# A change to a kernel

A Trainium2 kernel in raw Bass. Each change is traced through the code before it is run; then its result is given, and at the end why.

## The inputs

From the reference program:

~~~python
kernel_name = 'mk_flamingo_gated_d2_seqx_r4_6bc519'
~~~

The reference program's inputs, by name, type and shape:

~~~text
x: float32 [8, 512, 256]
ctx_1024: float32 [8, 512, 256]
fside_BxSx4_0: float32 [8, 512, 4]
g_xattn: float32 [2]
g_ffn: float32 [2]
L0_xattn_Wq: float32 [1024, 256]
L0_xattn_bq: float32 [1024]
L0_xattn_Wk: float32 [1024, 256]
L0_xattn_bk: float32 [1024]
L0_xattn_Wv: float32 [1024, 256]
L0_xattn_bv: float32 [1024]
L0_xattn_Wo: float32 [256, 1024]
L0_xattn_bo: float32 [256]
L0_xattn_Wg: float32 [16, 16]
L0_xattn_bg: float32 [16]
L0_ffn_in_proj_w: float32 [768, 256]
L0_ffn_in_proj_b: float32 [768]
L0_ffn_out_proj_w: float32 [256, 256]
L0_ffn_out_proj_b: float32 [256]
L0_ffn_ln1_g: float32 [256]
L0_ffn_ln1_b: float32 [256]
L0_ffn_ln2_g: float32 [256]
L0_ffn_ln2_b: float32 [256]
L0_ffn_wg: float32 [256, 8]
L0_ffn_w1: float32 [8, 256, 1024]
L0_ffn_b1: float32 [8, 1024]
L0_ffn_w2: float32 [8, 1024, 256]
L0_ffn_b2: float32 [8, 256]
L1_xattn_WQ: float32 [256, 256]
L1_xattn_bQ: float32 [256]
L1_xattn_WK: float32 [256, 256]
L1_xattn_bK: float32 [256]
L1_xattn_WV: float32 [256, 256]
L1_xattn_bV: float32 [256]
L1_xattn_Wl: float32 [256, 2048]
L1_xattn_bl: float32 [256]
L1_ffn_W_fc: float32 [1024, 256]
L1_ffn_W_proj: float32 [256, 1024]
~~~

## The kernel

This version passes the check below. Parts that the changes do not touch are left out, as marked.

~~~python
import math
from contextlib import ExitStack, contextmanager
import numpy as np
import concourse.bass as bass
from concourse import mybir
F32 = mybir.dt.float32
F16 = mybir.dt.float16
ALU = mybir.AluOpType
ACT = mybir.ActivationFunctionType
AXIS_X = mybir.AxisListType.X
P = 128
B, S, D = 8, 512, 256
C = D // P
T = B * S
H0, DK = 16, 64
PAIRS = H0 // 2
HG = H0 // 4
QB = S // P
NT = S // 32
KT = S // P
HM, DM = 4, 64
E, FF = 8, 1024
CAP = T // E
WAVE = 1000.0
TURN = 6.283185
ROUND = 12582912.0
WSCALE = 64.0
CLIP = 1e-6
EPS = 1e-5
MASKED = -1e30
SEP = 9
class Mark:
    def __init__(self, sem, value, order=0):
        self.sem, self.value, self.order = sem, value, order
def latest(marks):
    by_sem = {}
    for m in marks:
        if m is not None and (m.sem not in by_sem or by_sem[m.sem].order < m.order):
            by_sem[m.sem] = m
    return by_sem.values()
class Counter:
    def __init__(self, nc, name, table, prime=0):
        self.name, self.sem, self.table = name, nc.alloc_semaphore(name), table
        self.base, self.k, self.frames = prime, 0, []
        self.total = 0
    def enter(self, loop, i):
        per = self.table["per"].get((loop, self.name), 1)
        self.frames.append((loop, self.base, self.k, per, self.total))
        self.base, self.k = (self.base + self.k) + i * per if per else self.base + self.k, 0
    def leave(self, rounds):
        loop, base, k, _, _ = self.frames.pop()
        per = self.table["new_per"][(loop, self.name)] = self.k
        self.base, self.k = base, k + rounds * per
    def mark(self, ins, name=None, step=1):
        ins.then_inc(self.sem, step)
        self.k += step
        self.total += step
        if name is not None:
            self.table["new_names"][(self.name, name)] = self.k
        return Mark(self.sem, self.base + self.k, self.total)
    def now(self):
        return Mark(self.sem, self.base + self.k, self.total)
    def before(self, name):
        per, entered = self.frames[-1][3:]
        k = self.table["names"].get((self.name, name), 1) - per
        return Mark(self.sem, self.base + k, entered + k)
class Engine:
    def __init__(self, nc, name, eng, table, prime):
        self.e = eng
        self.count = Counter(nc, name, table, prime)
        if prime:
            eng.sem_inc(self.count.sem, prime)
    def wait(self, *marks):
        for m in latest(marks):
            self.e.wait_ge(m.sem, m.value)
    def __call__(self, ins_of, *marks, name=None):
        self.wait(*marks)
        return self.count.mark(ins_of(self.e), name)
def build(nc, table, io):
    o = io.__getitem__
    PRIME = 1200
# ... lines 82 to 85 left out
    dmas = {}
    def dma_counter(name):
        if name not in dmas:
            dmas[name] = Counter(nc, "dma_" + name, table)
            assert not loops, name
        return dmas[name]
    loops = []
    @contextmanager
    def loop(name, n):
        with nc.Fori(0, n) as i:
            loops.append(name)
            every = [pe.count, act.count, dve.count, pool.count, *dmas.values()]
            for c in every:
                c.enter(name, i)
            yield i
            for c in every:
                c.leave(n)
            loops.pop()
    def load(name, dst, src, *marks, eng=None):
        q = eng or nc.sync
        for m in latest(marks):
            q.wait_ge(m.sem, m.value)
        return dma_counter(name).mark(q.dma_start(dst, src), step=16)
    for name in ("const", "wx", "x", "xres", "ctx", "x1out", "z", "w1", "w2", "b1", "wb", "x1in0", "x1in1", "ctx10", "ctx11",
                 "out0", "out1"):
        dma_counter(name)
    def barrier():
        nc.all_engine_barrier()
    def sb(ctx, name, shape, dt=F32):
        return ctx.enter_context(nc.sbuf_tensor(name, shape, dt))
    x1_dram = nc.dram_tensor("x1_scratch", (B, C, P, S), F32, kind="Internal").ap()
    with ExitStack() as top:
        bank = [top.enter_context(nc.psum_tensor(f"bank{i}", [P, 512], F32)) for i in range(8)]
        ident = sb(top, "ident", [P, P])
# ... lines 120 to 124 left out
        def col(name, c=0):
            k = COLS.index((name, c))
            return cols[:, k:k + 1]
# ... lines 128 to 135 left out
        def matmul(out, pairs, *marks, name=None):
            pe.wait(*marks)
            for n, (lhsT, rhs) in enumerate(pairs):
                last = nc.tensor.matmul(out, lhsT, rhs, start=(n == 0), stop=(n == len(pairs) - 1))
            return pe.count.mark(last, name)
        def interleave(*streams):
            left = list(streams)
            while left:
                for pair in list(left):
                    for _ in range(pair[1]):
                        if next(pair[0], left) is left:
                            left.remove(pair)
                            break
        def layernorm(src, dst, sq, std, mean_ps, var_ps, ready, free, scale=None, shift=None,
                      shaped=lambda a: a):
            out = []
            for _ in layernorm_steps(src, dst, sq, std, mean_ps, var_ps, ready, free, scale, shift, shaped, out):
                pass
            return out
        def layernorm_steps(src, dst, sq, std, mean_ps, var_ps, ready, free, scale=None, shift=None,
                            shaped=lambda a: a, out=None):
            m_mean = matmul(mean_ps, [(ones_mean[:, :], src(c)) for c in range(C)], *ready, *free)
            yield
            m_sq = []
            for c in range(C):
                m_c = dve(lambda e: e.tensor_tensor(shaped(dst(c)), src(c), shaped(mean_ps), ALU.subtract), m_mean)
                m_sq.append(act(lambda e: e.activation(sq[:, c, :], dst(c), ACT.Square), m_c))
            yield
            m_var = matmul(var_ps, [(ones_mean[:, :], sq[:, c, :]) for c in range(C)], m_sq[-1])
            m_std = act(lambda e: e.activation(std[:, :], var_ps, ACT.Sqrt, bias=eps_col[:, 0:1]), m_var)
            yield
            m_r = dve(lambda e: e.reciprocal(std[:, :], std[:, :]), m_std)
            for c in range(C):
                m = dve(lambda e: e.tensor_tensor(dst(c), dst(c), std[:, :], ALU.mult), m_r)
                if scale is not None:
                    m = dve(lambda e: e.tensor_scalar(dst(c), dst(c), scale(c), shift(c), ALU.mult, ALU.add), m)
                out.append(m)
            yield
        with ExitStack() as ctx:
# ... lines 175 to 190 left out
            xres = sb(ctx, "xres", [P, C, S])
# ... lines 192 to 243 left out
            def load_next(b):
                load("x", xin[:, :, :], o("xT")[bass.ds(b, 1)].rearrange("o c p s -> p (o c) s"))
                load("x", box[:, :], o("boxT")[bass.ds(b, 1)].rearrange("o k s -> (o k) s"))
                load("ctx", cin[:, :, :], o("ctxT")[bass.ds(b, 1)].rearrange("o c p s -> p (o c) s"))
            def keys(banks):
                for i in range(PAIRS):
                    k = banks[i % 2]
                    m = matmul(bank[k][:, :], [(wk[:, c, i * P:(i + 1) * P], cin[:, c, :]) for c in range(C)],
                               dmas["ctx"].now(), bank_free[k])
                    bank_free[k] = act(lambda e: e.activation(kT[:, i, :], bank[k][:, :], ACT.Identity,
                                                              bias=col("bk", i)), m)
                    yield
            def values_by_key(banks):
                for i in range(2 * KT):
                    kt, n, k = i // 2, i % 2, banks[i % 2]
                    m = matmul(bank[k][:, :], [(cin[:, c, kt * P:(kt + 1) * P], wv[:, c, n * 512:(n + 1) * 512])
                                               for c in range(C)], dmas["ctx"].now(), bank_free[k])
                    bank_free[k] = act(lambda e: e.activation(vv[:, kt, n * 512:(n + 1) * 512], bank[k][:, :],
                                                              ACT.Copy), m)
                    yield
            def queries(banks, heads_read):
                m_xn = []
                yield from layernorm_steps(lambda c: xin[:, c, :], lambda c: xn[:, c, :], lnsq, std,
                                           bank[banks[0]][:, :], bank[banks[1]][:, :], [dmas["x"].now()],
                                           [bank_free[k] for k in banks], out=m_xn)
                for i in range(PAIRS):
                    k = banks[i % 2]
                    m = matmul(bank[k][:, :], [(wq[:, c, i * P:(i + 1) * P], xn[:, c, :]) for c in range(C)],
                               *m_xn, bank_free[k])
                    bank_free[k] = dve(lambda e: e.tensor_scalar(qT[:, i, :], bank[k][:, :], col("bq", i),
                                                                 DK ** -0.5, ALU.add, ALU.mult), m, *heads_read)
                    yield
# ... lines 276 to 287 left out
                def clip(j0):
                    for j in range(j0, j0 + 4):
                        m = act(lambda e: e.activation(feat32[:, j, 0, :], rb, ACT.Abs, bias=cen_b[:, 0, j:j + 1]))
                        m = dve(lambda e: e.tensor_scalar(feat32[:, j, 0, :], feat32[:, j, 0, :],
                                                          cen_b[:, 1, j:j + 1], 1e-3, ALU.mult, ALU.max), m)
                    return m
                def wrap(j0, m):
                    quad = slice(j0, j0 + 4)
                    m = dve(lambda e: e.tensor_scalar(feat32[:, quad, 0, :], feat32[:, quad, 0, :],
                                                      col("pix_freq"), None, ALU.mult), m)
                    m = dve(lambda e: e.tensor_scalar(feat32[:, quad, 1, :], feat32[:, quad, 0, :],
                                                      ROUND, -ROUND, ALU.add, ALU.add), m)
                    return dve(lambda e: e.tensor_tensor(feat32[:, quad, 0, :], feat32[:, quad, 0, :],
                                                         feat32[:, quad, 1, :], ALU.subtract), m)
# ... lines 302 to 376 left out
            def block_diagonals(g, q, *marks):
                s = g % 2
                act.wait(*marks)
                for h in range(2):
                    rows = slice(64 * h, 64 * h + 64)
                    src = qT[rows, 2 * g:2 * g + 2, bass.ds(q * P, P)].rearrange("p a (j i) -> p a j i", i=32)
                    act(lambda e: e.activation(qbd[rows, s, :, :, 32 * h:32 * h + 32], src, ACT.Copy))
                for h in range(4):
                    rows = slice(32 * h, 32 * h + 32)
                    src = sepA[rows, g, bass.ds(q * P, P)].rearrange("p (j i) -> p j i", i=32)
                    m = act(lambda e: e.activation(abd[rows, s, :, 32 * h:32 * h + 32], src, ACT.Copy))
                return m
            def transition(done, b):
                read = []
                last = project_out(done, read) if done is not None else iter(())
                next(last, None)
                interleave((features(b, [4, 5]), 2), (keys([2, 3]), 1), (last, 1), (values_by_key([4, 5]), 1),
                           (queries([6, 7], read), 1))
                block_diagonals(0, 0, dve.count.now())
                if done is not None:
                    m = dmas["x1out"].now()
                    nc.sync.wait_ge(m.sem, m.value)
                barrier()
            def attention_tiles():
                with loop("qblock", QB) as q:
                    NTILE = HG * QB
# ... lines 403 to 407 left out
                    def finish_tile(t):
                        s = t % 2
                        free = m_TR[t - 2] if t >= 2 else pe.count.before(f"tr{t + 14}")
                        m_stt[t] = dve(lambda e: e.scalar_tensor_tensor(
                            pb[:, s, :], Gb[s][:, :], CLIP * WSCALE, eb[:, s, :], ALU.max, ALU.mult,
                            accum_out=small[:, s, 0:1]), m_G[t], m_exp[t], free, name=f"stt{t}")
                        m = dve(lambda e: e.reciprocal(small[:, s, 1:2], small[:, s, 0:1]), m_stt[t])
                        m_P[t] = dve(lambda e: e.tensor_scalar(pb[:, s, :], pb[:, s, :], small[:, s, 1:2], None,
                                                               ALU.mult), m, name=f"P{t}")
                    def transpose_tile(t):
                        s, g, j = t % 2, t // QB, t % QB
                        free = m_ev[t - 2] if t >= 2 else act.count.before(f"ev{t + 14}")
                        pe.wait(m_P[t], free)
                        for kt in range(KT):
                            last = nc.tensor.transpose(Tb[s][:, kt * P:(kt + 1) * P],
# ... lines 423 to 425 left out
                        m_ev[t] = act(lambda e: e.activation(
                            ptT[:, g % 2, :, :, 32 * j:32 * j + 32],
                            Tb[s][:, :].rearrange("p (k h i) -> p k h i", k=KT, h=4), ACT.Copy),
                            m_TR[t], free, name=f"ev{t}")
                    def values(g):
                        out = Ob[g % 2]
                        pe.wait(m_ev[QB * g + QB - 1], m_ov.get(g - 2) or dve.count.before(f"ov{g + 2}"))
                        for a in range(2):
                            for kt in range(KT):
                                for h in range(2):
                                    hh = 2 * a + h
                                    last = nc.tensor.matmul(
                                        out[64 * h:64 * h + 64, a * P:(a + 1) * P],
                                        vv[:, kt, (4 * g + hh) * DK:(4 * g + hh + 1) * DK],
                                        ptT[:, g % 2, kt, hh, :], start=(kt == 0), stop=(kt == KT - 1))
                        m_pv[g] = pe.count.mark(last, f"pv{g}")
                        for a in range(2):
                            m_ov[g] = dve(lambda e: e.tensor_scalar(
                                qT[:, 2 * g + a, bass.ds(q * P, P)], out[:, a * P:(a + 1) * P],
                                col("bv", 2 * g + a), None, ALU.add), m_pv[g], name=f"ov{g}" if a else None)
                    for t in range(NTILE):
                        s, g, j = t % 2, t // QB, t % QB
                        if j == 0:
                            pe.wait(m_bd[g])
                        pe.wait(m_exp[t - 2] if t >= 2 else act.count.before(f"exp{t + 14}"))
                        for a in range(2):
                            last = nc.tensor.matmul(Sb[s][64 * a:64 * a + 64, :], qbd[:, g % 2, a, j, :],
                                                    kT[:, 2 * g + a, :], start=True, stop=True)
                        m_S[t] = pe.count.mark(last, f"S{t}")
                        grp = q * QB + j
                        pe.wait(m_stt[t - 2] if t >= 2 else dve.count.before(f"stt{t + 14}"))
                        nc.tensor.matmul(Gb[s][:, :], abd[:, g % 2, j, :], sepB[:, :], start=True, stop=False)
                        for f in range(2):
# ... lines 459 to 491 left out
            def attention():
                attention_tiles()
                barrier()
            def tiles_of(b, more):
                load("xres", xres[:, :, :], o("xT")[bass.ds(b, 1)].rearrange("o c p s -> p (o c) s"))
                if more:
                    load_next(b + 1)
                attention()
# ... lines 500 to 505 left out
            for _ in project_out(B - 1, []):
                pass
            nc.sync.wait_ge(dmas["x1out"].now().sem, dmas["x1out"].now().value)
            barrier()
        with ExitStack() as outer:
            y1T = sb(outer, "y1T", [P, C, T])
# ... lines 512 to 514 left out
            b12 = sb(outer, "b12", [E, D])
            with ExitStack() as ctx:
                w_in = sb(ctx, "w_in", [P, C, 3 * D])
                w_out = sb(ctx, "w_out", [P, C, D])
                mask = sb(ctx, "mask", [P, P])
                zin = sb(ctx, "zin", [P, C, B, 64])
                z = sb(ctx, "z", [P, C, 512])
                sq = sb(ctx, "sq", [P, C, 512])
                std = sb(ctx, "stdb", [P, 512])
                qk = sb(ctx, "qk", [P, 4, 4, P])
                vt = sb(ctx, "vt", [P, 4, D])
                sm = sb(ctx, "sm", [P, 2, HM, P])
                pt = sb(ctx, "pt", [P, 2, HM, P])
                stat = sb(ctx, "stat", [P, 2, 3, HM])
                oT = sb(ctx, "oT", [P, C, 512])
                yb = sb(ctx, "yb", [P, C, 512])
                w1e = sb(ctx, "w1e", [P, FF // P, D])
                w2e = sb(ctx, "w2e", [P, FF // P, D])
                b1e = sb(ctx, "b1e", [P, FF // P, E])
                load("wb", w_in[:, :, :], o("in_wT").rearrange("(c p) n -> p c n", p=P))
                load("wb", w_out[:, :, :], o("out_wT").rearrange("(c p) n -> p c n", p=P))
                load("wb", mask[:, :], o("mask"))
                load("wb", b12[:, :], o("b2"))
                barrier()
                with loop("experts", E) as x:
                    barrier()
                    a = load("w1", w1e[:, :, :], o("w1T")[bass.ds(x, 1)].rearrange("o (k p) d -> p (o k) d", p=P))
                    c_ = load("w2", w2e[:, :, :], o("w2")[bass.ds(x, 1)].rearrange("o (k p) d -> p (o k) d", p=P))
                    d_ = load("b1", b1e[:, :, :], o("b1x")[bass.ds(x, 1)].rearrange("o p k e -> p (o k) e"))
                    for c in range(C):
                        m = matmul(bank[c][:, 0:D], [(w1e[:, k, c * P:(c + 1) * P], w2e[:, k, :])
                                                     for k in range(FF // P)], a, c_)
                        act(lambda e: e.activation(w12[:, bass.ds(x, 1), c, :].rearrange("p o d -> p (o d)"),
                                                   bank[c][:, 0:D], ACT.Copy), m)
                    m = matmul(bank[2][0:E, 0:D], [(b1e[:, k, :], w2e[:, k, :]) for k in range(FF // P)], d_)
                    dve(lambda e: e.tensor_tensor(b12[:, :], b12[:, :], bank[2][0:E, 0:D], ALU.add), m,
                        dmas["wb"].now())
                barrier()
                with loop("mha", S // 64) as sblk:
                    barrier()
                    for c in range(C):
                        z_in = load("z", zin[:, c, :, :],
                                    x1_dram[:, c, :, bass.ds(sblk * 64, 64)].rearrange("b p s -> p b s"))
                    m_z = layernorm(lambda c: zin[:, c, :, :].rearrange("p b (t s) -> p t b s", t=4),
                                    lambda c: z[:, c, :], sq, std, bank[0][:, :], bank[1][:, :], [z_in], [],
                                    shaped=lambda a: a.rearrange("p (t b s) -> p t b s", t=4, b=B))
                    free = {}
                    for i in range(4):
                        k = 2 + i % 2
                        m = matmul(bank[k][:, :], [(w_in[:, c, i * P:(i + 1) * P], z[:, c, :]) for c in range(C)],
                                   *m_z, free.get(k))
                        free[k] = dve(lambda e: e.tensor_scalar(
                            qk[:, i, :, :].rearrange("p t n -> p (t n)"), bank[k][:, :], col("b_in", i),
                            DM ** -0.5 if i < 2 else 1.0, ALU.add, ALU.mult), m)
                    for t in range(4):
                        k = 4 + t % 2
                        m = matmul(bank[k][:, 0:D], [(z[:, c, t * P:(t + 1) * P], w_in[:, c, 2 * D:3 * D]) for c in range(C)],
                                   free.get(k))
                        free[k] = act(lambda e: e.activation(vt[:, t, :], bank[k][:, 0:D], ACT.Copy), m)
                    m_q = dve.count.now()
                    m_exp, m_pt, m_tr, m_pv, m_ov, m_sub = {}, {}, {}, {}, {}, {}
                    for t in range(4):
                        s = t % 2
                        pe.wait(m_q, m_sub.get(t - 2), free.get(2 + s), free.get(4 + s))
                        for h in range(HM):
                            rows = slice(64 * (h % 2), 64 * (h % 2) + 64)
                            last = nc.tensor.matmul(bank[s + 4 * (h % 2)][:, (h // 2) * P:(h // 2 + 1) * P],
                                                    qk[rows, h // 2, t, :], qk[rows, 2 + h // 2, t, :],
                                                    start=True, stop=True)
                        m = pe.count.mark(last)
                        for h in range(2):
                            m_sub[t] = dve(lambda e: e.tensor_tensor(
                                sm[:, s, h:HM:2, :],
                                bank[s + 4 * h][:, 0:2 * P].rearrange("p (h k) -> p h k", h=2),
                                mask[:, :].unsqueeze(1).to_broadcast([P, 2, P]), ALU.add), m,
                                m_tr.get(t - 2))
                        m = dve(lambda e: e.tensor_reduce(stat[:, s, 0, :], sm[:, s, :, :], AXIS_X, ALU.max),
# ... lines 592 to 595 left out
                            m_e = act(lambda e: e.activation(sm[:, s, h, :], sm[:, s, h, :], ACT.Exp,
                                                             bias=stat[:, s, 0, h:h + 1],
                                                             accum_out=stat[:, s, 1, h:h + 1]), m)
                        m = dve(lambda e: e.reciprocal(stat[:, s, 2, :], stat[:, s, 1, :]), m_e)
                        for h in range(HM):
                            m_p = dve(lambda e: e.tensor_scalar(sm[:, s, h, :], sm[:, s, h, :],
                                                                stat[:, s, 2, h:h + 1], None, ALU.mult), m)
                        pe.wait(m_p, m_pt.get(t - 2))
                        for h in range(HM):
                            last = nc.tensor.transpose(bank[2 + s][:, h * P:(h + 1) * P], sm[:, s, h, :],
                                                       ident[:, :])
                        m_tr[t] = pe.count.mark(last)
                        m_pt[t] = act(lambda e: e.activation(
                            pt[:, s, :, :], bank[2 + s][:, :].rearrange("p (h k) -> p h k", h=HM), ACT.Copy),
                            m_tr[t], m_pv.get(t - 2))
                        pe.wait(m_pt[t], m_ov.get(t - 2))
                        for h in range(HM):
                            last = nc.tensor.matmul(
                                bank[6 + s][64 * (h % 2):64 * (h % 2) + 64, (h // 2) * P:(h // 2 + 1) * P],
                                vt[:, t, h * DM:(h + 1) * DM], pt[:, s, h, :], start=True, stop=True)
                        m_pv[t] = pe.count.mark(last)
                        for c in range(C):
                            m_ov[t] = dve(lambda e: e.tensor_scalar(
                                oT[:, c, t * P:(t + 1) * P], bank[6 + s][:, c * P:(c + 1) * P],
                                col("b_in", 4 + c), None, ALU.add), m_pv[t])
                    for c in range(C):
                        m = matmul(bank[4 + c][:, :], [(w_out[:, i, c * P:(c + 1) * P], oT[:, i, :])
                                                       for i in range(C)], m_ov[3])
                        m_r = dve(lambda e: e.scalar_tensor_tensor(z[:, c, :], bank[4 + c][:, :], col("b_out", c),
                                                                   z[:, c, :], ALU.add, ALU.add), m)
                    layernorm(lambda c: z[:, c, :], lambda c: yb[:, c, :], sq, std, bank[0][:, :],
                              bank[1][:, :], [m_r], [], lambda c: col("ln1_g", c), lambda c: col("ln1_b", c))
                    for c in range(C):
                        y_v = y1T[:, c, :].rearrange("p (b s) -> p b s", b=B)[:, :, bass.ds(sblk * 64, 64)]
                        dve(lambda e: e.tensor_copy(y_v.rearrange("p b (t s) -> p t b s", t=4),
                                                    yb[:, c, :].rearrange("p (t b s) -> p t b s", t=4, b=B)),
                            dve.count.now())
                barrier()
            with ExitStack() as ctx:
                wg = sb(ctx, "wg", [P, C, E])
                tri = sb(ctx, "tri", [P, P])
                ones = sb(ctx, "ones", [P, P])
                rank = sb(ctx, "rank", [P, E])
                ys = sb(ctx, "ys", [P, C, S])
                NTT = T // P
# ... lines 641 to 647 left out
                dve(lambda e: e.memset(ones[:, :], 1.0))
                nc.sync.wait_ge(m_w.sem, m_w.value)
                barrier()
                with loop("logits", B) as b:
                    for c in range(C):
                        m = dve(lambda e: e.tensor_copy(ys[:, c, :], y1T[:, c, bass.ds(b * S, S)]),
                                pe.count.before("lg"), name="ys")
                    pe.wait(m, dve.count.before("lgc"))
                    for t in range(KT):
                        for c in range(C):
# ... lines 658 to 664 left out
                def chain(ins_of):
                    return dve(ins_of, dve.count.now())
# ... lines 667 to 676 left out
                m = act(lambda e: e.activation(wrk[:, :, :], wrk[:, :, :], ACT.Exp), m_hot)
                dve.wait(m)
                chain(lambda e: e.tensor_reduce(top1[:, :, 0], wrk[:, :, :], AXIS_X, ALU.add))
                chain(lambda e: e.reciprocal(top1[:, :, 0], top1[:, :, 0]))
                flat = "p t e -> p (t e)"
                m_in = matmul(bank[0][:, 0:NTT * E], [(tri[:, :], hot[:, :, :].rearrange(flat))], m_hot)
                m_tot = matmul(bank[1][:, 0:NTT * E], [(ones[:, :], hot[:, :, :].rearrange(flat))])
                dve.wait(m_tot)
                chain(lambda e: e.memset(pre[0][:, 0:1, :], 0.0))
                chain(lambda e: e.tensor_copy(pre[0][:, 1:NTT, :].rearrange(flat), bank[1][:, 0:(NTT - 1) * E]))
# ... lines 687 to 700 left out
            with ExitStack() as ctx:
# ... lines 702 to 709 left out
                def flat(a):
                    return a[:, :, :].rearrange("p c s -> p (c s)")
                class Stream:
                    def __init__(self, n):
                        self.n, self.bank = n, bank[4 * n:4 * n + 4]
                        for name, shape in (("xb", [P, C, S]), ("cb", [P, C, S]), ("cs", [P, KT, E]),
                                            ("cT", [E, S]), ("wide", [P, 4, S]), ("yn", [P, C, S]),
                                            ("sq", [P, C, S]), ("std", [P, S]), ("q1", [P, C, S]),
                                            ("k1", [P, C, S]), ("v1", [P, KT, D]), ("st1", [P, 2, 4]),
                                            ("pT1", [P, KT, S]), ("x3", [P, C, S]), ("y", [P, C, S]),
                                            ("mem", [P, C, S])):
                            self.__dict__[name] = sb(ctx, f"{name}_{n}", shape)
                        self.spikes_done = None
# ... lines 723 to 728 left out
                for i, part in enumerate(wl_in):
                    v = part[:, :, :].rearrange("p h (c n) -> p h c n", c=C)
                    m_w = load("wb", v, wl_dram[:, 4 * i:4 * i + 4])
                    wl8 += [v[:, h] for h in range(4)]
                nc.sync.wait_ge(m_w.sem, m_w.value)
                barrier()
                dve(lambda e: e.tensor_tensor(wls[:, :, :], wl8[0], wl8[1], ALU.add))
# ... lines 736 to 738 left out
                barrier()
                def layer1(st, b):
                    xb, cb, cs, cT, yn, sq, std, q1, k1, v1, st1, pT1 = (
                        st.xb, st.cb, st.cs, st.cT, st.yn, st.sq, st.std, st.q1, st.k1, st.v1, st.st1, st.pT1)
# ... lines 743 to 746 left out
                    m = dve(lambda e: e.tensor_copy(cs[:, :, :], coef[:, bass.ds(b * KT, KT), :]))
                    pe.wait(m)
                    for t in range(KT):
                        last = nc.tensor.transpose(bk[0][0:E, t * P:(t + 1) * P], cs[:, t, :], ident[:, :])
# ... lines 751 to 754 left out
                    ye = [st.wide[:, 0:2, :], st.wide[:, 2:4, :]]
                    pe.wait(m_cT)
                    for c in range(C):
                        nc.tensor.matmul(acc[c][:, :], b12[:, c * P:(c + 1) * P], cT[:, :], start=True, stop=False)
                    m_w, m_a = {}, {}
                    yv = [y1T[:, c, bass.ds(b * S, S)] for c in range(C)]
                    def weigh(x):
                        k = x % 2
                        m = matmul(bk[k][:, :], [(ident[0:E, x:x + 1].to_broadcast([E, P]), cT[:, :])], m_w.get(x - 2), m_cT)
                        for c in range(C):
                            m_w[x] = dve(lambda e: e.tensor_tensor(ye[k][:, c, :], yv[c], bk[k][:, :], ALU.mult),
                                         m, m_a.get(x - 2))
                    weigh(0)
                    for x in range(E):
                        if x + 1 < E:
                            weigh(x + 1)
                        pe.wait(m_w[x])
                        for c in range(C):
                            for i in range(C):
# ... lines 774 to 797 left out
                    for _ in layernorm_steps(lambda c: r[:, c, :], lambda c: yn[:, c, :], sq, std, bk[0][:, :],
# ... lines 799 to 801 left out
                        yield
                    dve.wait(x_in)
                    for c in range(C):
                        m = dve(lambda e: e.scalar_tensor_tensor(xb[:, c, :], yn[:, c, :], TF0, xb[:, c, :],
# ... lines 806 to 822 left out
                    def softmax(t):
                        s = t % 2
                        m_S[t] = matmul(bk[s][:, :], [(q1[:, c, t * P:(t + 1) * P], k1[:, c, :])
                                                      for c in range(C)], m_q, m_v, m_e.get(t - 2))
                        m = dve(lambda e: e.tensor_reduce(st1[:, s, 0:1], bk[s][:, :], AXIS_X, ALU.max), m_S[t],
                                m_e.get(t - 2))
                        m = dve(lambda e: e.tensor_scalar(st1[:, s, 1:2], st1[:, s, 0:1], -1.0, None, ALU.mult), m)
                        m_e[t] = act(lambda e: e.activation(p1[:, s, :], bk[s][:, :], ACT.Exp,
                                                            bias=st1[:, s, 1:2], accum_out=st1[:, s, 2:3]),
                                     m, m_tr.get(t - 2))
                    def normalise(t):
                        s = t % 2
                        m = dve(lambda e: e.reciprocal(st1[:, s, 3:4], st1[:, s, 2:3]), m_e[t])
                        m_p[t] = dve(lambda e: e.tensor_scalar(p1[:, s, :], p1[:, s, :], st1[:, s, 3:4], None,
                                                               ALU.mult), m)
                    def turn(t):
                        s = t % 2
                        pe.wait(m_p[t], free[2 + s])
                        for kt in range(KT):
                            last = nc.tensor.transpose(bk[2 + s][:, kt * P:(kt + 1) * P],
                                                       p1[:, s, kt * P:(kt + 1) * P], ident[:, :])
                        m_tr[t] = pe.count.mark(last)
                        m_ev[t] = free[2 + s] = act(lambda e: e.activation(
                            pT1[:, :, t * P:(t + 1) * P],
                            bk[2 + s][:, :].rearrange("p (k i) -> p k i", k=KT), ACT.Copy), m_tr[t])
# ... lines 848 to 877 left out
                    def project(i):
                        pe.wait(m_h[i], free[2], free[3])
                        for c in range(C):
                            last = nc.tensor.matmul(bk[2 + c][:, :], wpr[:, i, c * P:(c + 1) * P], hb[:, i % 4, :],
                                                    start=(i == 0), stop=(i == FF // P - 1))
                        m_pr[i] = pe.count.mark(last)
# ... lines 884 to 895 left out
                    for c in range(C):
                        dve(lambda e: e.tensor_copy(st.y[:, c, :], bk[2 + c][:, :]), m_pr[FF // P - 1])
                def spikes(st, b):
                    y, mem = flat(st.y), flat(st.mem)
                    now = dve.count.now
# ... lines 901 to 915 left out
                def both_spikes(done):
                    for st in streams:
                        yield from spikes(st, 2 * done + st.n)
                def pair(n, done):
                    a, b = (layer1(st, 2 * n + st.n) for st in streams)
                    sp = both_spikes(done) if done is not None else iter(())
                    for _ in range(LAG):
                        next(a)
                        next(sp, None)
                    interleave((a, 1), (b, 1), (sp, 1))
                    for st in streams:
                        if done is not None:
                            nc.sync.wait_ge(st.spikes_done.sem, st.spikes_done.value)
                        st.spikes_done = None
                    barrier()
# ... lines 931 to 935 left out
                for st in streams:
                    nc.sync.wait_ge(st.spikes_done.sem, st.spikes_done.value)
                barrier()
LAG = 8
COLS = [(n, c) for n, k in (("bq", 8), ("bk", 8), ("bv", 8), ("bo", 2), ("b_in", 6), ("b_out", 2),
                            ("ln1_g", 2), ("ln1_b", 2), ("ln2_g", 2), ("ln2_b", 2), ("L1bq", 2), ("L1bk", 2),
                            ("L1bv", 2), ("L1bl", 2), ("pix_freq", 1), ("sep_freq", 1), ("phase1", 1),
                            ("phase2", 1), ("a_high", 1), ("a_low", 1), ("b_high", 1), ("b_low", 1),
                            ("quarter", 1)) for c in range(k)]
def shape_constants():
# ... lines 946 to 948 left out
    const = {"ident": np.eye(P, dtype=f), "fold": (p[:, None] % 32 == p[None, :] % 32).astype(f),
             "tri": (p[:, None] <= p[None, :]).astype(f),
             "rank": np.tile(np.arange(E, 0, -1, dtype=f), (P, 1)),
# ... lines 952 to 955 left out
    col = {}
# ... lines 957 to 975 left out
def kernel(**inputs):
# ... lines 977 to 979 left out
    const, col = shape_constants()
    def chunks(a):
        return a.reshape(-1, P).T
    def features_first(a):
        return np.ascontiguousarray(a.transpose(0, 2, 1)).reshape(B, C, P, S)
# ... lines 985 to 1009 left out
    b1x = np.zeros((E, P, FF // P, E), np.float32)
# ... lines 1011 to 1023 left out
    def program(table):
        nc = bacc.Bacc("TRN2", target_bir_lowering=False, num_devices=1)
        io = {k: nc.dram_tensor("in_" + k, a.shape, mybir.dt.from_np(a.dtype), kind="ExternalInput").ap()
              for k, a in arrays.items()}
        io["out"] = nc.dram_tensor("out_0", (B, C, P, S), F32, kind="ExternalOutput").ap()
        build(nc, table, io)
        return nc
# ... lines 1031 to 1040 left out
~~~

## The check

Each version is built for the chip and then run in the instruction-level simulator with its race detector on. The run must end, and the outputs must be finite and agree with the reference within bounds. A version can fail by a data race, a semaphore race, a deadlock, NaN or inf, wrong values, a read of memory that it has not written, or a refusal by the build. The simulator fills memory that was never written with NaN and refuses most reads of bytes that still belong to an earlier tile.

## Change 1, to the kernel above

~~~diff
--- before.py
+++ after.py
@@ -106,7 +106,7 @@
         for m in latest(marks):
             q.wait_ge(m.sem, m.value)
         return dma_counter(name).mark(q.dma_start(dst, src), step=16)
-    for name in ("const", "wx", "x", "xres", "ctx", "x1out", "z", "w1", "w2", "b1", "wb", "x1in0", "x1in1", "ctx10", "ctx11",
+    for name in ("const", "wx", "x", "xres", "ctx", "x1out", "w1_0", "w1_1", "x1all", "wb", "x1in0", "x1in1", "ctx10", "ctx11",
                  "out0", "out1"):
         dma_counter(name)
     def barrier():
@@ -517,75 +517,87 @@
                 w_in = sb(ctx, "w_in", [P, C, 3 * D])
                 w_out = sb(ctx, "w_out", [P, C, D])
                 mask = sb(ctx, "mask", [P, P])
-                zin = sb(ctx, "zin", [P, C, B, 64])
-                z = sb(ctx, "z", [P, C, 512])
-                sq = sb(ctx, "sq", [P, C, 512])
-                std = sb(ctx, "stdb", [P, 512])
-                qk = sb(ctx, "qk", [P, 4, 4, P])
-                vt = sb(ctx, "vt", [P, 4, D])
-                sm = sb(ctx, "sm", [P, 2, HM, P])
-                pt = sb(ctx, "pt", [P, 2, HM, P])
-                stat = sb(ctx, "stat", [P, 2, 3, HM])
-                oT = sb(ctx, "oT", [P, C, 512])
-                yb = sb(ctx, "yb", [P, C, 512])
-                w1e = sb(ctx, "w1e", [P, FF // P, D])
-                w2e = sb(ctx, "w2e", [P, FF // P, D])
-                b1e = sb(ctx, "b1e", [P, FF // P, E])
                 load("wb", w_in[:, :, :], o("in_wT").rearrange("(c p) n -> p c n", p=P))
                 load("wb", w_out[:, :, :], o("out_wT").rearrange("(c p) n -> p c n", p=P))
                 load("wb", mask[:, :], o("mask"))
-                load("wb", b12[:, :], o("b2"))
-                barrier()
-                with loop("experts", E) as x:
-                    barrier()
-                    a = load("w1", w1e[:, :, :], o("w1T")[bass.ds(x, 1)].rearrange("o (k p) d -> p (o k) d", p=P))
-                    c_ = load("w2", w2e[:, :, :], o("w2")[bass.ds(x, 1)].rearrange("o (k p) d -> p (o k) d", p=P))
-                    d_ = load("b1", b1e[:, :, :], o("b1x")[bass.ds(x, 1)].rearrange("o p k e -> p (o k) e"))
+                m_wb = load("wb", b12[:, :], o("b2"))
+                for c in range(C):
+                    load("x1all", y1T[:, c, :].rearrange("p (b s) -> p b s", b=B),
+                         x1_dram[:, c, :, :].rearrange("b p s -> p b s"))
+                w1e = [sb(ctx, f"w1e{i}", [P, FF // P, D]) for i in range(2)]
+                w2e = [sb(ctx, f"w2e{i}", [P, FF // P, D]) for i in range(2)]
+                b1e = [sb(ctx, f"b1e{i}", [P, FF // P, E]) for i in range(2)]
+                def load_expert(x, i):
+                    load(f"w1_{i}", w1e[i][:, :, :], o("w1T")[bass.ds(x, 1)].rearrange("o (k p) d -> p (o k) d", p=P))
+                    load(f"w1_{i}", w2e[i][:, :, :], o("w2")[bass.ds(x, 1)].rearrange("o (k p) d -> p (o k) d", p=P))
+                    load(f"w1_{i}", b1e[i][:, :, :], o("b1x")[bass.ds(x, 1)].rearrange("o p k e -> p (o k) e"))
+                def expert(x, i, more=True):
+                    pe.wait(dmas[f"w1_{i}"].now())
+                    if more:
+                        load_expert(x + 1, 1 - i)
                     for c in range(C):
-                        m = matmul(bank[c][:, 0:D], [(w1e[:, k, c * P:(c + 1) * P], w2e[:, k, :])
-                                                     for k in range(FF // P)], a, c_)
+                        m = matmul(bank[c][:, 0:D], [(w1e[i][:, k, c * P:(c + 1) * P], w2e[i][:, k, :])
+                                                     for k in range(FF // P)])
                         act(lambda e: e.activation(w12[:, bass.ds(x, 1), c, :].rearrange("p o d -> p (o d)"),
                                                    bank[c][:, 0:D], ACT.Copy), m)
-                    m = matmul(bank[2][0:E, 0:D], [(b1e[:, k, :], w2e[:, k, :]) for k in range(FF // P)], d_)
+                    m = matmul(bank[2][0:E, 0:D], [(b1e[i][:, k, :], w2e[i][:, k, :]) for k in range(FF // P)])
                     dve(lambda e: e.tensor_tensor(b12[:, :], b12[:, :], bank[2][0:E, 0:D], ALU.add), m,
-                        dmas["wb"].now())
-                barrier()
-                with loop("mha", S // 64) as sblk:
+                        dve.count.now())
                     barrier()
-                    for c in range(C):
-                        z_in = load("z", zin[:, c, :, :],
-                                    x1_dram[:, c, :, bass.ds(sblk * 64, 64)].rearrange("b p s -> p b s"))
-                    m_z = layernorm(lambda c: zin[:, c, :, :].rearrange("p b (t s) -> p t b s", t=4),
-                                    lambda c: z[:, c, :], sq, std, bank[0][:, :], bank[1][:, :], [z_in], [],
-                                    shaped=lambda a: a.rearrange("p (t b s) -> p t b s", t=4, b=B))
+                load_expert(0, 0)
+                dve.wait(m_wb)
+                expert(0, 0)
+                with loop("experts", E // 2 - 1) as n:
+                    expert(2 * n + 1, 1)
+                    expert(2 * n + 2, 0)
+                expert(E - 1, 1, False)
+                class Stream:
+                    def __init__(self, n):
+                        self.n, self.bank = n, bank[4 * n:4 * n + 4]
+                        for name, shape in (("z", [P, C, 512]), ("sq", [P, C, 512]), ("std", [P, 512]),
+                                            ("qk", [P, 4, 4, P]),
+                                            ("vt", [P, 4, D]), ("sm", [P, 2, HM, P]), ("pt", [P, 2, HM, P]),
+                                            ("stat", [P, 2, 3, HM]), ("oT", [P, C, 512]), ("yb", [P, C, 512])):
+                            self.__dict__[name] = sb(ctx, f"mha_{name}{n}", shape)
+                mha_streams = []
+                def mha(st, sblk):
+                    z, sq, std, qk, vt, sm, pt, stat, oT, yb = (
+                        st.z, st.sq, st.std, st.qk, st.vt, st.sm, st.pt, st.stat, st.oT, st.yb)
+                    bk = st.bank
+                    place = [y1T[:, c, :].rearrange("p (b s) -> p b s", b=B)[:, :, bass.ds(sblk * 64, 64)]
+                             .rearrange("p b (t s) -> p t b s", t=4) for c in range(C)]
+                    m_z = []
+                    yield from layernorm_steps(
+                        lambda c: place[c], lambda c: z[:, c, :], sq, std, bk[0][:, :], bk[1][:, :], [], [],
+                        shaped=lambda a: a.rearrange("p (t b s) -> p t b s", t=4, b=B), out=m_z)
                     free = {}
                     for i in range(4):
                         k = 2 + i % 2
-                        m = matmul(bank[k][:, :], [(w_in[:, c, i * P:(i + 1) * P], z[:, c, :]) for c in range(C)],
+                        m = matmul(bk[k][:, :], [(w_in[:, c, i * P:(i + 1) * P], z[:, c, :]) for c in range(C)],
                                    *m_z, free.get(k))
-                        free[k] = dve(lambda e: e.tensor_scalar(
-                            qk[:, i, :, :].rearrange("p t n -> p (t n)"), bank[k][:, :], col("b_in", i),
+                        m_q = free[k] = dve(lambda e: e.tensor_scalar(
+                            qk[:, i, :, :].rearrange("p t n -> p (t n)"), bk[k][:, :], col("b_in", i),
                             DM ** -0.5 if i < 2 else 1.0, ALU.add, ALU.mult), m)
-                    for t in range(4):
-                        k = 4 + t % 2
-                        m = matmul(bank[k][:, 0:D], [(z[:, c, t * P:(t + 1) * P], w_in[:, c, 2 * D:3 * D]) for c in range(C)],
-                                   free.get(k))
-                        free[k] = act(lambda e: e.activation(vt[:, t, :], bank[k][:, 0:D], ACT.Copy), m)
-                    m_q = dve.count.now()
-                    m_exp, m_pt, m_tr, m_pv, m_ov, m_sub = {}, {}, {}, {}, {}, {}
-                    for t in range(4):
+                        k = i % 2
+                        m = matmul(bk[k][:, 0:D], [(z[:, c, i * P:(i + 1) * P], w_in[:, c, 2 * D:3 * D])
+                                                   for c in range(C)], free.get(k))
+                        m_v = free[k] = act(lambda e: e.activation(vt[:, i, :], bk[k][:, 0:D], ACT.Copy), m)
+                        yield
+                    m_sm, m_pt, m_tr, m_pv, m_ov, m_sub = {}, {}, {}, {}, {}, {}
+                    def scores(t):
                         s = t % 2
-                        pe.wait(m_q, m_sub.get(t - 2), free.get(2 + s), free.get(4 + s))
+                        pe.wait(m_q, m_sub.get(t - 1), m_v)
                         for h in range(HM):
                             rows = slice(64 * (h % 2), 64 * (h % 2) + 64)
-                            last = nc.tensor.matmul(bank[s + 4 * (h % 2)][:, (h // 2) * P:(h // 2 + 1) * P],
+                            at = (h // 2) * P
+                            last = nc.tensor.matmul(bk[h % 2][:, at:at + P],
                                                     qk[rows, h // 2, t, :], qk[rows, 2 + h // 2, t, :],
                                                     start=True, stop=True)
                         m = pe.count.mark(last)
                         for h in range(2):
                             m_sub[t] = dve(lambda e: e.tensor_tensor(
                                 sm[:, s, h:HM:2, :],
-                                bank[s + 4 * h][:, 0:2 * P].rearrange("p (h k) -> p h k", h=2),
+                                bk[h][:, 0:2 * P].rearrange("p (h k) -> p h k", h=2),
                                 mask[:, :].unsqueeze(1).to_broadcast([P, 2, P]), ALU.add), m,
                                 m_tr.get(t - 2))
                         m = dve(lambda e: e.tensor_reduce(stat[:, s, 0, :], sm[:, s, :, :], AXIS_X, ALU.max),
@@ -596,41 +608,70 @@
                             m_e = act(lambda e: e.activation(sm[:, s, h, :], sm[:, s, h, :], ACT.Exp,
                                                              bias=stat[:, s, 0, h:h + 1],
                                                              accum_out=stat[:, s, 1, h:h + 1]), m)
-                        m = dve(lambda e: e.reciprocal(stat[:, s, 2, :], stat[:, s, 1, :]), m_e)
+                        m_sm[t] = m_e
+                    def normalise(t):
+                        s = t % 2
+                        m = dve(lambda e: e.reciprocal(stat[:, s, 2, :], stat[:, s, 1, :]), m_sm[t])
+                        m_sm[t] = dve(lambda e: e.tensor_tensor(
+                            sm[:, s, :, :], sm[:, s, :, :],
+                            stat[:, s, 2, :].unsqueeze(2).to_broadcast([P, HM, P]), ALU.mult), m)
+                    def turn(t):
+                        s = t % 2
+                        pe.wait(m_sm[t], m_pt.get(t - 1), m_q)
                         for h in range(HM):
-                            m_p = dve(lambda e: e.tensor_scalar(sm[:, s, h, :], sm[:, s, h, :],
-                                                                stat[:, s, 2, h:h + 1], None, ALU.mult), m)
-                        pe.wait(m_p, m_pt.get(t - 2))
-                        for h in range(HM):
-                            last = nc.tensor.transpose(bank[2 + s][:, h * P:(h + 1) * P], sm[:, s, h, :],
-                                                       ident[:, :])
+                            last = nc.tensor.transpose(bk[2][:, h * P:(h + 1) * P], sm[:, s, h, :], ident[:, :])
                         m_tr[t] = pe.count.mark(last)
                         m_pt[t] = act(lambda e: e.activation(
-                            pt[:, s, :, :], bank[2 + s][:, :].rearrange("p (h k) -> p h k", h=HM), ACT.Copy),
+                            pt[:, s, :, :], bk[2][:, :].rearrange("p (h k) -> p h k", h=HM), ACT.Copy),
                             m_tr[t], m_pv.get(t - 2))
-                        pe.wait(m_pt[t], m_ov.get(t - 2))
+                    def values(t):
+                        s = t % 2
+                        pe.wait(m_pt[t], m_ov.get(t - 1))
                         for h in range(HM):
+                            at = (h // 2) * P
                             last = nc.tensor.matmul(
-                                bank[6 + s][64 * (h % 2):64 * (h % 2) + 64, (h // 2) * P:(h // 2 + 1) * P],
+                                bk[3][64 * (h % 2):64 * (h % 2) + 64, at:at + P],
                                 vt[:, t, h * DM:(h + 1) * DM], pt[:, s, h, :], start=True, stop=True)
                         m_pv[t] = pe.count.mark(last)
                         for c in range(C):
                             m_ov[t] = dve(lambda e: e.tensor_scalar(
-                                oT[:, c, t * P:(t + 1) * P], bank[6 + s][:, c * P:(c + 1) * P],
+                                oT[:, c, t * P:(t + 1) * P],
+                                bk[3][:, c * P:(c + 1) * P],
                                 col("b_in", 4 + c), None, ALU.add), m_pv[t])
+                    for t in range(4 + 2):
+                        if t < 4:
+                            scores(t)
+                        if 1 <= t < 5:
+                            normalise(t - 1)
+                            turn(t - 1)
+                        if t >= 2:
+                            values(t - 2)
+                        yield
                     for c in range(C):
-                        m = matmul(bank[4 + c][:, :], [(w_out[:, i, c * P:(c + 1) * P], oT[:, i, :])
-                                                       for i in range(C)], m_ov[3])
-                        m_r = dve(lambda e: e.scalar_tensor_tensor(z[:, c, :], bank[4 + c][:, :], col("b_out", c),
+                        m = matmul(bk[c][:, :], [(w_out[:, i, c * P:(c + 1) * P], oT[:, i, :])
+                                                 for i in range(C)], m_ov[3])
+                        m_r = dve(lambda e: e.scalar_tensor_tensor(z[:, c, :], bk[c][:, :], col("b_out", c),
                                                                    z[:, c, :], ALU.add, ALU.add), m)
-                    layernorm(lambda c: z[:, c, :], lambda c: yb[:, c, :], sq, std, bank[0][:, :],
-                              bank[1][:, :], [m_r], [], lambda c: col("ln1_g", c), lambda c: col("ln1_b", c))
+                    yield
+                    m_y = []
+                    yield from layernorm_steps(
+                        lambda c: z[:, c, :], lambda c: yb[:, c, :], sq, std, bk[2][:, :], bk[3][:, :], [m_r], [],
+                        out=m_y)
                     for c in range(C):
-                        y_v = y1T[:, c, :].rearrange("p (b s) -> p b s", b=B)[:, :, bass.ds(sblk * 64, 64)]
-                        dve(lambda e: e.tensor_copy(y_v.rearrange("p b (t s) -> p t b s", t=4),
-                                                    yb[:, c, :].rearrange("p (t b s) -> p t b s", t=4, b=B)),
-                            dve.count.now())
+                        dve(lambda e: e.tensor_scalar(
+                            place[c], yb[:, c, :].rearrange("p (t b s) -> p t b s", t=4, b=B),
+                            col("ln1_g", c), col("ln1_b", c), ALU.mult, ALU.add), m_y[c])
+                for i in range(2):
+                    mha_streams.append(Stream(i))
+                x1_here = dmas["x1all"].now()
+                nc.sync.wait_ge(x1_here.sem, x1_here.value)
                 barrier()
+                with loop("mha", S // 128) as n:
+                    a, b = (mha(st, 2 * n + st.n) for st in mha_streams)
+                    for _ in range(MHA_LAG):
+                        next(a)
+                    interleave((a, 1), (b, 1))
+                    barrier()
             with ExitStack() as ctx:
                 wg = sb(ctx, "wg", [P, C, E])
                 tri = sb(ctx, "tri", [P, P])
@@ -936,6 +977,7 @@
                 for st in streams:
                     nc.sync.wait_ge(st.spikes_done.sem, st.spikes_done.value)
                 barrier()
+MHA_LAG = 4
 LAG = 8
 COLS = [(n, c) for n, k in (("bq", 8), ("bk", 8), ("bv", 8), ("bo", 2), ("b_in", 6), ("b_out", 2),
                             ("ln1_g", 2), ("ln1_b", 2), ("ln2_g", 2), ("ln2_b", 2), ("L1bq", 2), ("L1bk", 2),
~~~

### Trace

1. Hunks in order.
 - Names hunk: `"z", "w1", "w2", "b1"` leave the DMA counter list; `"w1_0", "w1_1", "x1all"` enter.
 - Phase head: the shared `zin`, `z`, `sq`, `qk` and the rest go. `x1_dram` is loaded whole into `y1T` on `x1all`. The expert buffers `w1e`, `w2e`, `b1e` become pairs.
 - Experts: one peeled, three trips of two, one peeled; each prefetches the next into the other buffer.
 - MHA: two `Stream`s, banks 0-3 and 4-7, run as generators, four trips; `place` reads and rewrites `y1T`.
 - Scores, normalise, turn and values are staggered over six steps. The ln1 affine moves to the final write.
 - `MHA_LAG = 4` is added at module level.

2. Expert indices. `expert(0, 0)` loads expert 1 into buffer 1. In the loop, n=0 runs 1 on buffer 1 (loads 2 into 0) and 2 on buffer 0 (loads 3 into 1). n=1 runs 3 and 4, and n=2 runs 5 and 6, loading 7 into buffer 1. The tail `expert(E - 1, 1, False)` runs 7. All eight occur once and no index passes 7.

3. Do the DMA counts meet their waits? Each load puts three marks of 16 on one counter, 48 in all. Before the loop `w1_0` = 48 and `w1_1` = 48. In trip n the first wait is `w1_1` at 48+48n: 48, 96, 144. Then `load_expert` raises `w1_0`, and the second wait is 48+48n+48: 96, 144, 192. The tail wait is `w1_1` = 48+3*48 = 192, which matches loads 1, 3, 5 and 7. Each wait asks for the full total issued on its semaphore up to then, so a part of those increments alone cannot satisfy it early. `enter` and `leave` give these values, since `per` is 48 for both.

4. Could the prefetch overwrite a buffer still being read, or increment a semaphore that still has an open wait? `load_expert(x + 1, 1 - i)` has no mark. The other buffer was read by expert x-1, whose last PE matmul is waited on by the DVE add into `b12`, followed by `barrier()`. The sync queue issues the new load after that barrier, and PE's wait on the same semaphore also preceded it. ACT's reads of `bank[c]` precede the same barrier, so the next expert's matmuls into banks 0-2 are ordered too.

5. Does the missing barrier after the `wb` loads matter? `m_wb` is the fourth mark on `wb`, covering all four transfers, and `dve.wait(m_wb)` precedes the first `b12` add. PE's later reads of `w_in` and `w_out` follow the barrier at the end of `expert(0, 0)`, which DVE reaches after that wait. Successive `b12` adds carry `dve.count.now()`. Closed.

6. Who fills `y1T` before MHA reads it? Two `x1all` loads, 32 in total; sync waits on `x1_here` and then `barrier()`. The source is complete because sync waits on `x1out` before the previous phase's last barrier. Per c, the destination is `[P, 8, 512]` and the source `p b s` has the same shape. The column for (b, s) is b*512+s, and `place` picks 64 s-values per b, as the old `y_v` did.

7. Space. One stream holds seven 4096-byte tensors, `std` 2048, `qk` 8192 and `stat` 96: 39008 bytes, or 78016 for two. Expert pairs take 33280, `w_in`/`w_out`/`mask` 8704, `y1T` 32768, `w12` 16384 and `b12` 1024: about 170 KB per partition plus small constants. The Trainium skill's SBUF page gives about 208 KiB usable, so the margin is wide, though some outer tensors are left out.

8. First layernorm of a stream. Mean goes to `bk[0]` and variance to `bk[1]`, with no waits for a free bank; at trip start the barrier covers them. `place[c]` has shape [P,4,8,16], like the old `zin` view, and DVE subtracts with a shaped `mean_ps`. The Q/K matmuls wait on `*m_z`, which follows DVE's mean read, and the reciprocal that waited for ACT's read of `var_ps`. So the V matmul into `bk[0]` or `bk[1]`, later on PE, is safe with `free.get(k)` None for i=0 and 1. For i=2 and 3, `free` names the drain of i-2.

9. Scores banks. t=0 waits on `m_q` and `m_v`; `m_v` is the last ACT drain, covering banks 0 and 1. Later t wait on `m_sub.get(t - 1)`, set by the second subtract. Row tile 0 writes `bk[0]` and row tile 64 writes `bk[1]`, so the PSUM page's warning about different row tiles in one bank does not apply.

10. Is `sm` or `stat` reused too early? Emission is scores(0); scores(1), normalise(0), turn(0); scores(2), normalise(1), turn(1), values(0). At scores(2), the subtract waits on `m_tr[0]`, already set. DVE waited for `m_sm[0]`'s exps in normalise(0), so writing `stat[:, 0, 0, :]` follows ACT's bias reads. ACT's new sums wait on a DVE result after the old reciprocal. The visible code has no dictionary lookup ahead of its definition.

11. Normalise operand. `stat[:, s, 2, :]` is [P,4], unsqueezed to [P,4,1] and broadcast to [P,4,128], matching `sm[:, s, :, :]`. Both inputs are SBUF tensors starting at partition 0, and the product waits on the reciprocal. Each row of head h gets its own factor, as the removed loop gave.

12. Banks 2 and 3. turn(t) waits on `m_pt[t-1]` for `bk[2]`, and on `m_q` for the Q drains. values(t) waits on `m_ov[t-1]` for `bk[3]`; its first use follows `m_q`, already waited on by PE. `pt[s]` is rewritten after `m_pv[t-2]`: turn(2) sits in step 3, values(0) in step 2, so the mark exists. The two halves of `bk[3]` are separate quadrants, each matmul a complete group.

13. Tail of a stream. Output projection uses `bk[0]` and `bk[1]` after `m_ov[3]`, later on DVE than `m_sub[3]`. The second layernorm uses `bk[2]`, whose last drain `m_pt[3]` PE waited on in values(3), and `bk[3]`, drained by `m_ov[3]`. `std` is rewritten after PE passed `m_z`. The affine write waits on `m_y[c]` and keeps the per-c gain and shift.

14. Can stream 0's final `place` write meet stream 1's read? The columns differ, 128n to 128n+63 against the next 64. Stream 1's first steps are also emitted long before stream 0 ends, with DVE waiting on their mean matmul. The trips 0 to 3 cover sblk 0 to 7. `barrier()` ends each trip.

15. Deadlock across streams? Both are emitted in one program order, and every mark names an earlier instruction, so no cycle forms. `MHA_LAG` of 4 consumes exactly the four layernorm yields. One open point: `m_exp` is dropped from the dictionaries, and lines 592 to 595 are left out; nothing printed in MHA uses it.

16. Weighing. No fault follows from the printed lines. The riskiest new access is the unmarked prefetch into the other expert buffer, closed by the `barrier()` ending `expert`; next is the single-bank reuse, closed by `m_sub.get(t - 1)`, `m_pt.get(t - 1)` and `m_ov.get(t - 1)`. The forecast is that the version passes.

Verdict before the run: it passes the check (chance of passing: 86 in 100).

### Result

The version passed the check.

## Why change 1 passed

A near version failed with a semaphore race:

~~~text
SemaphoreRace: PE (I-4908) waits for semaphore $110 dma_w1 >= 48, which can be met by SP (I-4900) (incremented it to 16), SP (I-4901) (incremented it to 32), SP (I-4902) (incremented it to 48) and also by SP (I-4905) (incremented it to 64), SP (I-4906) (incremented it to 80), SP (I-4907) (incremented it to 96): on hardware the wait may pass after either.
~~~

From that version to this one (the hunks that bear on the fault; 6 others are left out):

~~~diff
--- before.py
+++ after.py
@@ -107,5 +107,5 @@
             q.wait_ge(m.sem, m.value)
         return dma_counter(name).mark(q.dma_start(dst, src), step=16)
-    for name in ("const", "wx", "x", "xres", "ctx", "x1out", "w1", "wb", "x1in0", "x1in1", "ctx10", "ctx11",
+    for name in ("const", "wx", "x", "xres", "ctx", "x1out", "w1_0", "w1_1", "x1all", "wb", "x1in0", "x1in1", "ctx10", "ctx11",
                  "out0", "out1"):
         dma_counter(name)
@@ -529,10 +529,11 @@
                 b1e = [sb(ctx, f"b1e{i}", [P, FF // P, E]) for i in range(2)]
                 def load_expert(x, i):
-                    load("w1", w1e[i][:, :, :], o("w1T")[bass.ds(x, 1)].rearrange("o (k p) d -> p (o k) d", p=P))
-                    load("w1", w2e[i][:, :, :], o("w2")[bass.ds(x, 1)].rearrange("o (k p) d -> p (o k) d", p=P))
-                    m = load("w1", b1e[i][:, :, :], o("b1x")[bass.ds(x, 1)].rearrange("o p k e -> p (o k) e"))
-                    return m
-                def multiply_expert(x, i, loaded):
-                    pe.wait(loaded)
+                    load(f"w1_{i}", w1e[i][:, :, :], o("w1T")[bass.ds(x, 1)].rearrange("o (k p) d -> p (o k) d", p=P))
+                    load(f"w1_{i}", w2e[i][:, :, :], o("w2")[bass.ds(x, 1)].rearrange("o (k p) d -> p (o k) d", p=P))
+                    load(f"w1_{i}", b1e[i][:, :, :], o("b1x")[bass.ds(x, 1)].rearrange("o p k e -> p (o k) e"))
+                def expert(x, i, more=True):
+                    pe.wait(dmas[f"w1_{i}"].now())
+                    if more:
+                        load_expert(x + 1, 1 - i)
                     for c in range(C):
                         m = matmul(bank[c][:, 0:D], [(w1e[i][:, k, c * P:(c + 1) * P], w2e[i][:, k, :])
@@ -543,10 +544,4 @@
                     dve(lambda e: e.tensor_tensor(b12[:, :], b12[:, :], bank[2][0:E, 0:D], ALU.add), m,
                         dve.count.now())
-                def expert(x, i, more=True):
-                    loaded = dmas["w1"].now()
-                    pe.wait(loaded)
-                    if more:
-                        load_expert(x + 1, 1 - i)
-                    multiply_expert(x, i, None)
                     barrier()
                 load_expert(0, 0)
~~~

The easiest place to break was the prefetch. `load_expert(x + 1, 1 - i)` is issued on SP with no mark, while PE may still be waiting for the current expert.

In the near version all loads increment `dma_w1`. PE waits for 48 after `load_expert(0, 0)`, but the program goes straight on to expert 1's three loads. Nothing holds SP until PE's wait has passed or until the first three loads have landed. The message names this pair: I-4900 to I-4902 bring the count to 48, I-4905 to I-4907 to 96, and I-4908's wait for 48 can be met by either set.

The rule is in the message and in the DMA skill page, which asks for one semaphore per in-flight slot because a later DMA's early increments can fill an earlier count.

Here `load(f"w1_{i}", ...)` and `pe.wait(dmas[f"w1_{i}"].now())` give each buffer its own counter. During the wait for `w1_0` at 48 the prefetch raises only `w1_1`. The next increments of `w1_0` are issued in expert 1, after the `barrier()` that ends expert 0, which PE reaches only past its wait. The same barrier keeps the prefetch off a buffer still being read. The simulator pass covers this schedule; a chip was not run.

The trace in hindsight. Steps 3 and 4 decided it: separate counters per buffer, and the `barrier()` between PE's wait and the next increment of the same semaphore. Recounted, the waits 48, 96, 144, then 192 on `w1_1` agree with the code, as do the 39008 bytes per stream.

Step 4 also leans on `all_engine_barrier` holding until ACT's bank reads finish; its body is not printed. Step 10's "ACT's new sums wait on a DVE result" rests partly on lines 592 to 595, which are left out. Step 7 takes `w12` as 16384 bytes without its declaration. The pass settles the space and, in the simulator, the ordering of the single-bank reuse in steps 9 and 12.

To carry over. When loads are prefetched ahead of a wait, check whether the prefetch increments the very semaphore being waited on; if it does and the wait asks for less than the full total of that semaphore, something must hold the issuing queue until that wait has passed or until the increments it counts have arrived, or each in-flight buffer needs its own semaphore.
